# A change to a kernel

A Trainium2 kernel in raw Bass. Each change is traced through the code before it is run; then its result is given, and at the end why.

## The inputs

The reference program's inputs, by name, type and shape:

~~~text
L0_attn_x: float32 [4, 512, 128]
L0_attn_Wq: float32 [128, 128]
L0_attn_bq: float32 [128]
L0_attn_Wk: float32 [2, 128, 128]
L0_attn_bk: float32 [2, 128]
L0_attn_Wv: float32 [2, 128, 128]
L0_attn_bv: float32 [2, 128]
L0_attn_Wo: float32 [128, 128]
L0_attn_bo: float32 [128]
L0_attn_ln_g: float32 [128]
L0_attn_ln_b: float32 [128]
L0_ffn_gate_w: float32 [32, 128]
L0_ffn_gate_bias: float32 [32]
L0_ffn_expert_gate: float32 [32, 64, 128]
L0_ffn_expert_up: float32 [32, 64, 128]
L0_ffn_expert_down: float32 [32, 128, 64]
L0_ffn_shared_gate: float32 [128, 128]
L0_ffn_shared_up: float32 [128, 128]
L0_ffn_shared_down: float32 [128, 128]
L1_attn_W_up: float32 [128, 128]
L1_attn_W_v: float32 [128, 128]
L1_attn_W_proj: float32 [128, 128]
L1_attn_identity: float32 [128]
L1_attn_W_scan_raw: float32 [128, 128]
L1_ffn_gate_w: float32 [8, 128]
L1_ffn_gate_b: float32 [8]
L1_ffn_w1: float32 [8, 128, 512]
L1_ffn_b1: float32 [8, 512]
L1_ffn_w2: float32 [8, 512, 128]
L1_ffn_b2: float32 [8, 128]
~~~

## The kernel

This version passes the check below. Parts that the changes do not touch are left out, as marked.

~~~python
from contextlib import ExitStack
import numpy as np
import concourse.bass as bass
from concourse import mybir
F32 = mybir.dt.float32
BF16 = mybir.dt.bfloat16
F32R = mybir.dt.float32r
ALU = mybir.AluOpType
ACT = mybir.ActivationFunctionType
AX_X = mybir.AxisListType.X
P = 128
B, N = 4, 512
TB = N // P
NT = B * TB
E0, I0 = 32, 64
PAIRS = E0 * I0 // P
GROUPS, GE = 4, 8
TOP0 = 8
E1, H1 = 8, 512
HC = H1 // P
HEADS, HD = 16, 8
LANES, LD = 4, 32
LEVELS = 9
PAD = N // 2
LN_EPS = 1e-5
RMS_EPS = 1e-8
ROUTED = 2.5
FAR = -2.0 ** 127
EXP_LN = "natural_log_exp_and_others"
SHARED = 23500
POLAR = [(8.51425808, -25.281576, 18.7673094), (4.2570752, -3.16016629, 0.586476766),
# ... lines 32 to 36 left out
POLAR_PER_BATCH = len(POLAR) // B
POLAR_AT = 5
BQ, LN_G, LN_B, IDENTITY, BK = 0, 1, 2, 3, 4
N_COLS = 6
BV, BO = 0, 2 * P
N_ROWS = 3 * P
UNITS = PAIRS + 1
RING = 3
def item(n):
    return B + n
def downs(n):
    return n // PAIRS * UNITS + 1 + n % PAIRS + 1
def after(engine, semaphore, value):
    if not isinstance(value, int) or value > 0:
        engine.wait_ge(semaphore, value)
def build(nc, x_d, cols_d, rows_d, gate0_bias_d, gate1_bias_d, attn_w_d, gate0_d, wg_d, wu_d, wd_d,
          scan_raw_d, l1_w_d, gate1_d, w1_d, b1_d, w2_d, b2_d, out_d):
    ctx = ExitStack()
    with ctx:
        def sb(name, shape, dt=F32):
            return ctx.enter_context(nc.sbuf_tensor(name, shape, dt))
        def sem(name):
            return ctx.enter_context(nc.semaphore(name))
        shared = sb("shared", [P, SHARED])
        used = {0: 0, 1: 0}
        def carve(layer, shape):
            size = int(np.prod(shape[1:]))
            v = shared[:, used[layer]:used[layer] + size]
            used[layer] += size
            assert used[layer] <= SHARED
            dims = "abcdef"[:len(shape) - 1]
            if len(dims) > 1:
                v = v.rearrange(f"p ({' '.join(dims)}) -> p {' '.join(dims)}", **dict(zip(dims, shape[1:])))
            return v
        bank = [ctx.enter_context(nc.psum_tensor(f"bank{k}", [P, 512], F32)) for k in range(8)]
        G, U, GB, AT, Y, MISC = (0, 1), (2, 3), 4, 5, 6, 7
# ... lines 73 to 78 left out
        l1_w = sb("l1_w", [P, 3, P])
# ... lines 80 to 82 left out
        b2 = sb("b2", [E1, P])
# ... lines 84 to 87 left out
        xnT = sb("xnT", [P, B * N])
        xn1 = sb("xn1", [P, TB, P])
        state_ext = sb("state_ext", [P, B, TB + 1, P])
        x_tok = state_ext[:, :, 1:]
# ... lines 92 to 169 left out
        gate1 = sb("gate1", [P, NT, E1])
        left_tok = sb("left_tok", [P, B, TB, P])
        def at(start, shape):
            used[1] = start
            return carve(1, shape)
        mix = at(768, [P, 2, TB, LANES, LANES, LD])
        mix2 = at(5120, [P, 2, TB, LANES, 2, LD])
# ... lines 177 to 183 left out
        HT = NT // 2
        ecmp = at(13716, [P, HT, E1, E1])
        lsub = carve(1, [P, HT, E1])
        lexp = carve(1, [P, HT, E1])
        erank = carve(1, [P, HT, E1])
        emask = carve(1, [P, HT, E1])
        probs1 = carve(1, [P, HT, E1])
        z_sq = at(15268, [P, 2, TB, LANES, LD + 1])
        hT = at(16804, [P, HC, N])
        gate1T = at(16804, [P, B * N])[0:E1]
        acc = at(18852, [P, NT, P])
        qvT = at(7296, [P, B, N])
        v1T = at(16804, [P, B, N])
        score = bank[6][:, 0:2 * TB * LANES * LANES].rearrange("p (a j l m) -> p a j l m", a=2, j=TB, l=LANES)
        smax = sb("smax", [P, 2, TB, LANES])
        ssum = sb("ssum", [P, 2, TB, LANES])
        z_ms = sb("z_ms", [P, 2, TB, LANES])
        z_ln = sb("z_ln", [P, 2, TB, LANES])
        z_r = sb("z_r", [P, 2, TB, LANES])
        UP = (3, 4, 5, 3)
        FREE = (3, 4, 5, 7)
        S = {}
        def s(name):
            if name not in S:
                S[name] = sem(name)
            return S[name]
        for name in (
# ... lines 211 to 217 left out
            "at_pow s_mul s_done polar_ai_done polar_a_mm polar_gx_cp polar_ab_done polar_a2_mm polar_b_done "
            "polar_x_mm polar_x_cp l1_stat l1_var l1_pow l1_norm x1T_mm x1T_cp log1_mm log1_cp lsub_done "
            "lexp_done gate1_done g1T_mm g1T_cp acc_mm uptok_mm ld_identity ld_left0 ld_left1 ld_left2 ld_left3 state_mm sumT_cp "
            "left_tok_cp sum_done prod_done last_prod score_done smax_done ssub_done sexp_done ssum_done v_mm "
            "mix_done mix2_done z_done zsq_done zms_done zln_done "
            "zr_done zn_done xtok_done ffn_up ffn_relu ffn_down ffn_gated ffn_acc qT_mm v1_mm "
            "v1_cp qv_done yp_mm gl1_done o_mul o_done route1_step acc_done  ecmp_zero "
        ).split():
            s(name)
        block = ctx.enter_context(nc.Block())
        LD_ATTN, LD_L1 = 16 * 3, 16 * 5
        IDENT_READY, CONSTS = 3, 6
        @block.sync
        def _(sp):
            xv = x_d.rearrange("b (j p) c -> p b j c", p=P)
            for b in range(B):
                sp.dma_start(x[:, b * TB:(b + 1) * TB, :], xv[:, b]).then_inc(s(f"ld_x{b}"), 16)
            sp.dma_start(gate0_w[:], gate0_d).then_inc(s("ld_gate0"), 16)
            sp.dma_start(gate0_bias[:], gate0_bias_d.partition_broadcast(P)).then_inc(s("ld_gate0"), 16)
            sp.dma_start(wg[:, 0], wg_d[:, 0]).then_inc(s("ld_first"), 16)
            sp.dma_start(wu[:, 0], wu_d[:, 0]).then_inc(s("ld_first"), 16)
            sp.dma_start(polar_x[:], scan_raw_d).then_inc(s("ld_scan"), 16)
            sp.dma_start(wg[:, 1:5], wg_d[:, 1:5]).then_inc(s("ld_next"), 16)
            sp.dma_start(wu[:, 1:5], wu_d[:, 1:5]).then_inc(s("ld_next"), 16)
            sp.dma_start(attn_w[:], attn_w_d).then_inc(s("ld_attn"), 16)
            sp.dma_start(cols[:], cols_d).then_inc(s("ld_attn"), 16)
            sp.dma_start(rows[:], rows_d[0:N_ROWS].partition_broadcast(P)).then_inc(s("ld_attn"), 16)
            sp.dma_start(wg[:, 5:], wg_d[:, 5:]).then_inc(s("ld_wg"), 16)
            sp.dma_start(wu[:, 5:], wu_d[:, 5:]).then_inc(s("ld_wu"), 16)
            sp.dma_start(wd[:], wd_d).then_inc(s("ld_wd"), 16)
            sp.dma_start(l1_w[:], l1_w_d).then_inc(s("ld_l1"), 16)
            sp.dma_start(gate1_w[:], gate1_d).then_inc(s("ld_l1"), 16)
            sp.dma_start(gate1_bias[:], gate1_bias_d.partition_broadcast(P)).then_inc(s("ld_l1"), 16)
            sp.dma_start(b1[:], b1_d).then_inc(s("ld_l1"), 16)
            for b in range(B):
                sp.dma_start(state_ext[:, b, 0], rows_d[3 * P:4 * P].partition_broadcast(P)).then_inc(s("ld_identity"), 16)
            sp.dma_start(b2[:], b2_d).then_inc(s("ld_l1"), 16)
            sp.dma_start(w2[:, 0], w2_d[:, 0]).then_inc(s("ld_w2_0"), 16)
            sp.wait_ge(s("w_lo_done"), 10)
            sp.dma_start(w1, w1_d.rearrange("e p (u m) h -> p e u m h", m=2)).then_inc(s("ld_w1"), 16)
            def shift(k):
                b, d = k % B, 1 << k // B
                sp.wait_ge(s("xtok_done"), k + 1)
                if d == 1:
                    sp.dma_start(left_tok[d:P - 15, b], state_ext[0:P - 16, b, 1:TB + 1]).then_inc(s(f"ld_left{b}"), 16)
                    sp.dma_start(left_tok[P - 15:P, b], state_ext[P - 16:P - 1, b, 1:TB + 1]).then_inc(s(f"ld_left{b}"), 16)
                elif d < P:
                    sp.dma_start(left_tok[d:P, b], state_ext[0:P - d, b, 1:TB + 1]).then_inc(s(f"ld_left{b}"), 16)
                if d < P:
                    sp.dma_start(left_tok[0:d, b], state_ext[P - d:P, b, 0:TB]).then_inc(s(f"ld_left{b}"), 16)
                else:
                    j = d // P
                    sp.dma_start(left_tok[:, b, 0:j], state_ext[:, b, 0:1].broadcast_to([P, j, P])).then_inc(s(f"ld_left{b}"), 16)
                    sp.dma_start(left_tok[:, b, j:TB], state_ext[:, b, 1:TB + 1 - j]).then_inc(s(f"ld_left{b}"), 16)
            sp.wait_ge(s("ld_identity"), 16 * B)
            for k in range(LEVELS * B):
                shift(k)
                e, blk = divmod(k, B)
                if blk == 3 and e < E1 - 1:
                    after(sp, s("ffn_down"), e * B)
                    sp.dma_start(w2[:, (e + 1) % 2], w2_d[:, e + 1]).then_inc(s(f"ld_w2_{(e + 1) % 2}"), 16)
            ov = out_d.rearrange("b (j p) c -> p b j c", p=P)
            for b in range(B):
                sp.wait_ge(s("o_done"), b + 1)
                sp.dma_start(ov[:, b], x[:, b * TB:(b + 1) * TB, :]).then_inc(s("st_out"), 16)
            sp.wait_ge(s("st_out"), 16 * B)
        @block.gpsimd
        def _(pool):
# ... lines 286 to 313 left out
            def split_weights(m, w, units, n):
                g.tensor_copy(wgu_hi[:, m, units], w[:, units]).then_inc(s("w_hi_done"), 1)
                pool.wait_ge(s("w_hi_done"), n + 1)
                g.tensor_tensor(wgu_lo[:, m, units], w[:, units], wgu_hi[:, m, units], ALU.subtract).then_inc(s("w_lo_done"), 1)
            def token_rest(b):
                pool.wait_ge(s("xnT_hi_cp"), b + 1)
                part = slice(b * N, (b + 1) * N)
                g.tensor_tensor(xnT_lo[:, part], xnT[:, part], xnT_hi[:, part], ALU.subtract).then_inc(s("xnT_lo_done"), 1)
# ... lines 322 to 404 left out
                g.tensor_tensor(sum_tok[:, b % 2], left_tok[:, b], x_tok[:, b], ALU.add).then_inc(s("sum_done"), 1)
# ... lines 406 to 423 left out
            def scale_z(k, b):
                pool.wait_ge(s("zr_done"), k + 1)
                pool.wait_ge(s("xtok_done"), B + k)
                g.tensor_tensor(zn[:].rearrange("p j (l d) -> p j l d", l=LANES),
                                z[:, b % 2].rearrange("p j (l d) -> p j l d", l=LANES),
                                z_r[:, b % 2].unsqueeze(3).broadcast_to([P, TB, LANES, LD]), ALU.mult).then_inc(s("zn_done"), 1)
            def new_state(k, b):
                pool.wait_ge(s("zn_done"), k + 1)
                g.tensor_tensor(x_tok[:, b], zn[:], left_tok[:, b], ALU.add).then_inc(s("xtok_done"), 1)
            def slot(k, b, this=True, before=True, before2=True, ahead=True):
                if before:
                    halve_mix(k - 1, (b - 1) % B)
                    add_lanes(k - 1, (b - 1) % B)
                if before2:
                    scale_z(k - 2, (b - 2) % B)
                    new_state(k - 2, (b - 2) % B)
                if ahead:
                    sum_inputs(k + 1, (b + 1) % B)
                    last_product(k + 1, (b + 1) % B)
            def level(lev):
                for j in range(B):
                    slot(lev * B + (j + 1), (j + 1) % B)
# ... lines 446 to 454 left out
            for lev in range(1, LEVELS - 1):
                level(lev)
            top = LEVELS - 1
            slot(top * B + 1, 1)
            slot(top * B + 2, 2)
            slot(top * B + 3, 3, ahead=False)
            slot(top * B + 4, 0, this=False, ahead=False)
            slot(top * B + 5, 1, this=False, before=False, ahead=False)
        @block.tensor
        def _(pe):
            def mm(out, lhsT, rhs, start=True, stop=True):
                return nc.tensor.matmul(out, lhsT, rhs, start=start, stop=stop)
            def tr(out, in_, idm=None):
                return nc.tensor.transpose(out, in_, ident[:] if idm is None else idm)
            pe.wait_ge(s("const"), IDENT_READY)
# ... lines 470 to 542 left out
            def down(n):
                pe.wait_ge(s("h0_done"), n + 1)
                p = n % PAIRS
                mm(bank[Y][:], wd[:, 1 + p], h0[:, n % RING], False, p == PAIRS - 1).then_inc(s("dn_mm"), 1)
# ... lines 547 to 564 left out
            def turn_state(b):
                pe.wait_ge(s("state_done"), b + 1)
                tr(bank[AT][:, 0:P], state_o[:, 0:P]).then_inc(s("stT_mm"), 1)
            def state_output(b):
                pe.wait_ge(s("stT_cp"), b + 1)
                mm(bank[AT][:, 0:P], stateT[:], wo_c[:]).then_inc(s("so_mm"), 1)
# ... lines 571 to 624 left out
            def extras(b, p):
                if p == 0 and b > 0:
                    key_values(b)
                elif p == 2:
                    states(b)
                elif p == 3 and b > 0:
                    silu_y_tokens(b - 1)
                elif p == 5:
                    turn_state(b)
                elif p == 6:
                    state_output(b)
                elif p == 8:
                    attend(b, 0)
                elif p == 9:
                    attend(b, 1)
                elif p == 10 and b == B - 1:
                    router_logits(0)
                elif p == 14 and b > 0:
                    pe.wait_ge(s("polar_x_cp"), POLAR_PER_BATCH * (b + 1))
                    tokens_to_channels(b - 1, MISC)
                elif p == 15 and b > 0:
                    pe.wait_ge(s("ld_l1"), LD_L1)
                    scan_input(b - 1, MISC)
                if p == 15 and b < B - 1:
                    gates_to_rows(b + 1)
                polar_products(b, p)
# ... lines 651 to 666 left out
                    gate_rows(n)
                    if p == 2:
                        down_shared(b)
                    if n >= 2:
                        down(n - 2)
                    extras(b, p)
            def gated_biases():
                pe.wait_ge(s("ffn_acc"), (E1 - 1) * B)
                for b in range(B):
                    for j in range(TB):
                        last = tr(bank[FREE[b]][0:E1, j * P:(j + 1) * P], gate1[:, b * TB + j])
                    last.then_inc(s("g1T_mm"), 1)
                for b in range(B):
                    pe.wait_ge(s("g1T_cp"), b + 1)
                    for j in range(TB):
                        t = b * TB + j
                        last = mm(bank[FREE[b]][:, j * P:(j + 1) * P], gate1T[:, t * P:(t + 1) * P], b2[:])
                    last.then_inc(s("acc_mm"), 1)
            def sum_channels(k, b):
                pe.wait_ge(s("sum_done"), k + 1)
                if k == 0:
                    pe.wait_ge(s("silu_done"), item(B * PAIRS))
                after(pe, s("sumT_cp"), k)
                for j in range(TB):
                    last = tr(bank[0][:, j * P:(j + 1) * P], sum_tok[:, b % 2, j])
                last.then_inc(s("state_mm"), 1)
            def values(k, b):
                pe.wait_ge(s("sumT_cp"), k + 1)
                if k == 0:
                    pe.wait_ge(s("gu_done"), item(B * PAIRS))
                    pe.wait_ge(s("polar_x_cp"), len(POLAR))
                after(pe, s("mix_done"), k)
                for j in range(TB):
                    last = mm(bank[2][:, j * P:(j + 1) * P], sumT[:, b % 2, j * P:(j + 1) * P], polar_x[:])
                last.then_inc(s("v_mm"), 1)
            def expert_up(e, blk, c):
                if c == 0:
                    pe.wait_ge(s("x1lo_done"), blk + 1)
                    pe.wait_ge(s("w1_lo_done"), e + 1)
                if (e, blk, c) == (0, 0, 0):
                    pe.wait_ge(s("h0_done"), B * PAIRS)
                    pe.wait_ge(s("gate1_done"), 1)
                if c == HC - 1:
                    pe.wait_ge(s("ffn_relu"), (e * B + blk) * HC + 1)
                u, m = 2 * e + c // 2, c % 2
                tokens = slice(blk * N, (blk + 1) * N)
                mm(bank[UP[c]][:], wgu_hi[:, m, u], xnT_lo[:, tokens], True, False)
                mm(bank[UP[c]][:], wgu_hi[:, m, u], xnT_hi[:, tokens], False, False)
                mm(bank[UP[c]][:], wgu_lo[:, m, u], xnT_hi[:, tokens], False, True).then_inc(s("ffn_up"), 1)
            def expert_down(e, blk, tiles):
                n = e * B + blk
                if 0 in tiles:
                    pe.wait_ge(s("ffn_relu"), (n + 1) * HC)
                    if blk == 0:
                        pe.wait_ge(s(f"ld_w2_{e % 2}"), e // 2 * 16 + 16)
                    after(pe, s("ffn_gated"), n * TB)
                    after(pe, s("ffn_acc"), n - B)
                    if n == 0:
                        pe.wait_ge(s("route1_step"), 7 + 2)
                for j in tiles:
                    for c in range(HC):
                        last = mm(bank[7][:, j * P:(j + 1) * P], hT[:, c, j * P:(j + 1) * P],
                                  w2[:, e % 2, c], c == 0, c == HC - 1)
                if TB - 1 in tiles:
                    last.then_inc(s("ffn_down"), 1)
            def slot(k, b, this=True, ahead=True, up=None, down=None, then=None):
                if this:
                    values(k, b)
                if down:
                    expert_down(*down, range(TB))
                if then:
                    then()
                if up:
                    expert_up(*up, 0)
                    expert_up(*up, 1)
                if ahead:
                    sum_channels(k + 1, (b + 1) % B)
                if up:
                    expert_up(*up, 2)
                    expert_up(*up, 3)
            down(B * PAIRS - 2)
            sum_channels(0, 0)
            down(B * PAIRS - 1)
            silu_y_tokens(B - 1)
            values(0, 0)
            sum_channels(1, 1)
            tokens_to_channels(B - 1, MISC)
# ... lines 754 to 757 left out
            expert_up(0, 0, 1)
            sum_channels(2, 2)
            expert_up(0, 0, 2)
            expert_up(0, 0, 3)
            for k in range(2, E1 * B + 2):
                n = k - 2
                slot(k, k % B, up=divmod(n + 1, B) if n + 1 < E1 * B else None, down=divmod(n, B))
            slot(LEVELS * B - 2, B - 2, then=gated_biases)
            slot(LEVELS * B - 1, B - 1, ahead=False)
            pe.wait_ge(s("ffn_acc"), (E1 - 1) * B)
            pe.wait_ge(s("acc_done"), B)
            for b in range(B):
                mm(bank[FREE[b]][:], l1_w[:, 1], xnT[:, b * N:(b + 1) * N]).then_inc(s("v1_mm"), 1)
            pe.wait_ge(s("mix_done"), LEVELS * B)
            pe.wait_ge(s("prod_done"), LEVELS * B)
            def final_state(b):
                pe.wait_ge(s("xtok_done"), LEVELS * B + b + 1)
                for j in range(TB):
                    last = tr(bank[b][:, j * P:(j + 1) * P], x_tok[:, b, j])
                last.then_inc(s("qT_mm"), 1)
            def project(b):
                pe.wait_ge(s("qv_done"), b + 1)
                for j in range(TB):
                    last = mm(bank[b][:, j * P:(j + 1) * P], qvT[:, b, j * P:(j + 1) * P], l1_w[:, 2])
                last.then_inc(s("yp_mm"), 1)
            final_state(0)
            for b in range(1, B):
# ... lines 785 to 788 left out
        def _(act):
# ... lines 790 to 799 left out
            def channels_out0(b):
                act.wait_ge(s("xnT_mm"), b + 1)
                k = (GB, MISC)[b % 2]
                a.copy(xnT[:, b * N:(b + 1) * N], bank[k][:]).then_inc(s("xnT_cp"), 1)
                a.copy(xnT_hi[:, b * N:(b + 1) * N], bank[k][:]).then_inc(s("xnT_hi_cp"), 1)
            def token_sums_out(b):
                act.wait_ge(s("gram_mm"), b + 1)
                a.copy(gram[:, b], bank[(Y, AT)[b % 2]][:, 0:P + 1]).then_inc(s("gram_cp"), 1)
# ... lines 808 to 825 left out
            def silu_gate(i):
                act.wait_ge(s("g_mm"), i + 1)
                after(act, s("gu_done"), i - 1)
                a.activation(silu_g[:, i % 2], bank[G[i % 2]][:], ACT.Silu).then_inc(s("silu_done"), 1)
# ... lines 830 to 842 left out
            def turned_state_out(b):
                act.wait_ge(s("stT_mm"), b + 1)
                a.copy(stateT[:], bank[AT][:, 0:P]).then_inc(s("stT_cp"), 1)
            def state_output_out(b):
                act.wait_ge(s("so_mm"), b + 1)
                a.copy(state_o[:, P:2 * P], bank[AT][:, 0:P]).then_inc(s("so_cp"), 1)
# ... lines 849 to 861 left out
            def scan_input_out(b, k):
                act.wait_ge(s("uptok_mm"), b + 1)
                a.copy(x_tok[:, b].rearrange("p j c -> p (j c)"), bank[k][:]).then_inc(s("xtok_done"), 1)
            def extras(b, p):
                if p == 2 and b > 0:
                    silu_y(b - 1)
                elif p == 5:
                    turned_state_out(b)
                elif p == 6:
                    state_output_out(b)
                elif p == 8:
                    attended_out(b, 0)
                elif p == 9:
                    attended_out(b, 1)
                elif p == 12:
                    a.preload_act_table_set(EXP_LN)
                    if b > 0:
                        norm_roots("l1_var", "l1_pow", b - 1, 2)
                    attention_roots(b)
                    if b == B - 1:
                        router_exp(0)
                elif p == 14 and b > 0:
                    channels_out(b - 1, MISC)
                elif p == 15 and b > 0:
                    scan_input_out(b - 1, MISC)
                if p == 15 and b < B - 1:
                    gates_out0(b + 1)
            def router_exp(half):
                act.wait_ge(s("lsub_done"), half + 1)
                a.activation(lexp[:], lsub[:], ACT.Exp).then_inc(s("lexp_done"), 1)
            def gates_out0(b):
                act.wait_ge(s("g0T_mm"), b + 1)
                a.copy(gate0T[:, b * N:(b + 1) * N], bank[MISC if b == 0 else AT][:].bitcast(BF16)[0:3 * E0, 0:N]).then_inc(s("g0T_cp"), 1)
            silu_gate(2)
            silu_gate(3)
# ... lines 897 to 899 left out
            for b in range(B):
                for p in range(PAIRS):
                    n = b * PAIRS + p
                    if n >= 2:
                        silu_gate(item(n))
                    extras(b, p)
            def gates_out():
                for b in range(B):
                    act.wait_ge(s("g1T_mm"), b + 1)
                    a.copy(gate1T[:, b * N:(b + 1) * N], bank[FREE[b]][0:E1, :]).then_inc(s("g1T_cp"), 1)
            def sum_in(k, b):
                act.wait_ge(s("state_mm"), k + 1)
                a.copy(sumT[:, b % 2], bank[0][:]).then_inc(s("sumT_cp"), 1)
            def left_out(k, b):
                act.wait_ge(s(f"ld_left{b}"), 32 * (k // B + 1) + 16)
                after(act, s("prod_done"), k)
                a.copy(bank[1][:], left_tok[:, b].rearrange("p j c -> p (j c)")).then_inc(s("left_tok_cp"), 1)
            def expo(k, b):
                act.wait_ge(s("ssub_done"), k + 1)
                a.activation(sexp[:, b % 2], ssub[:, b % 2], ACT.Exp, scale=float(LD) ** -0.5).then_inc(s("sexp_done"), 1)
            def square(k, b):
                act.wait_ge(s("ssum_done"), k + 1)
                a.activation(z_sq[:, b % 2, :, :, LD], ssum[:, b % 2], ACT.Square, scale=(LD * RMS_EPS) ** 0.5).then_inc(s("zsq_done"), 1)
                act.wait_ge(s("z_done"), k + 1)
                a.activation(z_sq[:, b % 2, :, :, 0:LD], z[:, b % 2].rearrange("p j (l d) -> p j l d", l=LANES),
                             ACT.Square).then_inc(s("zsq_done"), 1)
            def rsqrt(k, b):
                act.wait_ge(s("zms_done"), k + 1)
                for lane in range(LANES):
                    a.activation(z_ln[:, b % 2, :, lane], z_ms[:, b % 2, :, lane], ACT.Ln,
                                 scale=float((1 + lane) ** 2) / LD).then_inc(s("zln_done"), 1)
                act.wait_ge(s("zln_done"), LANES * (k + 1))
                a.activation(z_r[:, b % 2], z_ln[:, b % 2], ACT.Exp, scale=-0.5).then_inc(s("zr_done"), 1)
            def relu(e, blk, c):
                act.wait_ge(s("ffn_up"), (e * B + blk) * HC + c + 1)
                after(act, s("ffn_down"), e * B + blk)
                a.activation(hT[:, c], bank[UP[c]][:], ACT.Relu, bias=b1[:, e, c:c + 1]).then_inc(s("ffn_relu"), 1)
            def gated(e, blk):
                n = e * B + blk
                act.wait_ge(s("gate1_done"), blk // 2 + 1)
                act.wait_ge(s("ffn_down"), n + 1)
                for j in range(TB):
                    t, y = blk * TB + j, bank[7][:, j * P:(j + 1) * P]
                    a.activation(acc[:, t] if e == 0 else y, y, ACT.Copy, scale=gate1[:, t, e:e + 1]).then_inc(s("ffn_gated"), 1)
            def slot(k, b, this=True, before=True, ahead=True, up=None, down=None, then=None):
                if ahead:
                    left_out(k + 1, (b + 1) % B)
                if this:
                    expo(k, b)
                if before:
                    square(k - 1, (b - 1) % B)
                if then:
                    then()
                if down:
                    gated(*down)
                if up:
                    relu(*up, 0)
                    relu(*up, 1)
                if before:
                    rsqrt(k - 1, (b - 1) % B)
                if ahead:
                    sum_in(k + 1, (b + 1) % B)
                if up:
                    relu(*up, 2)
                    relu(*up, 3)
            act.wait_ge(s("silu_done"), item(B * PAIRS))
            left_out(0, 0)
            sum_in(0, 0)
            silu_y(B - 1)
            a.preload_act_table_set(EXP_LN)
            left_out(1, 1)
            expo(0, 0)
# ... lines 972 to 981 left out
            relu(0, 0, 1)
            sum_in(2, 2)
            relu(0, 0, 2)
            relu(0, 0, 3)
            for k in range(2, E1 * B + 2):
                n = k - 2
                slot(k, k % B, up=divmod(n + 1, B) if n + 1 < E1 * B else None, down=divmod(n, B))
            slot(LEVELS * B - 2, B - 2, then=gates_out)
            slot(LEVELS * B - 1, B - 1, ahead=False)
            top = LEVELS - 1
            for b in range(B):
                act.wait_ge(s("v1_mm"), b + 1)
                a.copy(v1T[:, b], bank[FREE[b]][:]).then_inc(s("v1_cp"), 1)
            slot(top * B + 4, 0, this=False, ahead=False)
            for b in range(B):
                act.wait_ge(s("acc_done"), b + 1)
                a.activation(acc[:, b * TB:(b + 1) * TB], acc[:, b * TB:(b + 1) * TB], ACT.Silu).then_inc(s("gl1_done"), 1)
        @block.vector
        def _(dve):
            v = nc.vector
            tt, ts, stt = v.tensor_tensor, v.tensor_scalar, v.scalar_tensor_tensor
            def layer_norm(b, stat, var):
                layer_norm_stats(b, stat)
                layer_norm_moments(b, stat, var)
# ... lines 1006 to 1010 left out
            def layer_norm_moments(b, stat, var):
# ... lines 1012 to 1016 left out
                dve.wait_ge(s(stat), 2 * b + 2)
                ts(ln_var[:, t0:t0 + TB], ln_mv[:, t0:t0 + TB, 1], LN_EPS, None, ALU.add).then_inc(s(var), 1)
            def normalise(b, out_tile, pow_, norm):
                t0 = b * TB
# ... lines 1021 to 1035 left out
            STEPS = 20
# ... lines 1037 to 1192 left out
            def extras(b, p):
                if p == 0:
                    key_values_out(b)
                elif p == 2:
                    states_out(b)
                elif p == 4 and b > 0:
                    gate_tokens(b - 1)
                elif p == 6 and b > 0:
                    dve.wait_ge(s("x1_done"), b)
                    layer_norm_stats(b - 1, "l1_stat")
                elif p == 7 and b > 0:
                    layer_norm_moments(b - 1, "l1_stat", "l1_var")
                elif p == 10:
                    attention_stats(b)
                elif p == 11:
                    attention_moments(b)
                if b == B - 1:
                    if p == 11:
                        route1_logits(0)
                    elif p == 12:
                        route1_compare(0, range(0, E1 // 2))
                    elif p == 13:
                        route1_compare(0, range(E1 // 2, E1))
                    elif p == 14:
                        route1_ranks(0)
                    elif p == 15:
                        route1_gates(0)
                else:
                    if p == 1:
                        route_groups(b + 1)
                    elif p == 3:
                        route_tops(b + 1)
                    elif p == 5:
                        route_masks(b + 1)
                    elif p == 8:
                        route_ranks(b + 1)
                    elif p == 9:
                        route_best(b + 1)
                    elif p == 12:
                        route_weights(b + 1)
                    elif p == 13:
                        route_gates(b + 1)
                    elif p == 14:
                        route_parts(b + 1)
                polar_step(b, p)
# ... lines 1238 to 1243 left out
                v.tensor_reduce(lmax[:], logits1[:], AX_X, ALU.max).then_inc(s("route1_step"), 1)
# ... lines 1245 to 1262 left out
                v.tensor_reduce(erank[:], ecmp[:], AX_X, ALU.add).then_inc(s("route1_step"), 1)
                dve.wait_ge(s("lexp_done"), half + 1)
                v.tensor_reduce(lsum[:], lexp[:], AX_X, ALU.add).then_inc(s("route1_step"), 1)
                dve.wait_ge(s("route1_step"), n + 3)
                ts(emask[:], erank[:], 2.0, None, ALU.is_lt).then_inc(s("route1_step"), 1)
            def route1_gates(half):
                tiles, n = slice(half * HT, (half + 1) * HT), 7 * half
                dve.wait_ge(s("route1_step"), n + 4)
                v.reciprocal(lrec[:], lsum[:]).then_inc(s("route1_step"), 1)
                dve.wait_ge(s("route1_step"), n + 6)
                tt(probs1[:], lexp[:], lrec[:].unsqueeze(2).broadcast_to([P, HT, E1]), ALU.mult).then_inc(s("route1_step"), 1)
                dve.wait_ge(s("route1_step"), n + 7)
                tt(gate1[:, tiles], probs1[:], emask[:], ALU.mult).then_inc(s("gate1_done"), 1)
# ... lines 1276 to 1286 left out
            def products(k, b):
                dve.wait_ge(s("left_tok_cp"), k + 1)
                left = bank[1][:].rearrange("p (j l d) -> p j l d", j=TB, l=LANES).unsqueeze(3)
                right = x_tok[:, b].rearrange("p j (m d) -> p j m d", m=LANES)[:, :, 0:LANES - 1].unsqueeze(2)
                tt(prod[b % 2][:, :, :, 0:LANES - 1], left.broadcast_to([P, TB, LANES, LANES - 1, LD]),
                   right.broadcast_to([P, TB, LANES, LANES - 1, LD]), ALU.mult).then_inc(s("prod_done"), 1)
            def scores(k, b):
                dve.wait_ge(s("prod_done"), k + 1)
                dve.wait_ge(s("last_prod"), k + 1)
                v.tensor_reduce(score[:, b % 2], prod[b % 2][:], AX_X, ALU.add).then_inc(s("score_done"), 1)
            def score_max(k, b):
                dve.wait_ge(s("score_done"), k + 1)
                v.tensor_reduce(smax[:, b % 2], score[:, b % 2], AX_X, ALU.max).then_inc(s("smax_done"), 1)
            def softmax_shift(k, b):
                dve.wait_ge(s("smax_done"), k + 1)
                tt(ssub[:, b % 2], score[:, b % 2], smax[:, b % 2].unsqueeze(3).broadcast_to([P, TB, LANES, LANES]),
                   ALU.subtract).then_inc(s("ssub_done"), 1)
            def square_sum(k, b):
                dve.wait_ge(s("zsq_done"), 2 * k + 2)
                v.tensor_reduce(z_ms[:, b % 2], z_sq[:, b % 2], AX_X, ALU.add).then_inc(s("zms_done"), 1)
            def exp_sum(k, b):
                dve.wait_ge(s("sexp_done"), k + 1)
                v.tensor_reduce(ssum[:, b % 2], sexp[:, b % 2], AX_X, ALU.add).then_inc(s("ssum_done"), 1)
            def mix_values(k, b):
                dve.wait_ge(s("v_mm"), k + 1)
                dve.wait_ge(s("sexp_done"), k + 1)
                values = bank[2][:].rearrange("p (j m d) -> p j m d", j=TB, m=LANES).unsqueeze(2)
                tt(mix[:, b % 2], sexp[:, b % 2].unsqueeze(4).broadcast_to([P, TB, LANES, LANES, LD]),
                   values.broadcast_to([P, TB, LANES, LANES, LD]), ALU.mult).then_inc(s("mix_done"), 1)
            def expert_sum(e, blk):
                n = e * B + blk
                if e > 0:
                    dve.wait_ge(s("ffn_gated"), TB * (n + 1))
                    part = acc[:, blk * TB:(blk + 1) * TB].rearrange("p j c -> p (j c)")
                    tt(part, part, bank[7][:], ALU.add).then_inc(s("ffn_acc"), 1)
            def slot(k, b, this=True, before=True, summed=None):
                prev = (k - 1, (b - 1) % B)
                if this:
                    products(k, b)
                if summed:
                    expert_sum(*summed)
                if this:
                    scores(k, b)
                    score_max(k, b)
                    softmax_shift(k, b)
                if this:
                    exp_sum(k, b)
                    mix_values(k, b)
                if before:
                    square_sum(*prev)
            def last_batch_out():
                dve.wait_ge(s("x1T_mm"), B - 1)
                normalise(B - 1, lambda j: xn1[:, j], "l1_pow", "l1_norm")
# ... lines 1340 to 1351 left out
            route1_compare(1, range(E1))
            slot(2, 2)
            route1_ranks(1)
            route1_gates(1)
            for k in range(3, E1 * B + 2):
                slot(k, k % B, summed=divmod(k - 3, B))
            for k in range(2, B):
                slot((LEVELS - 1) * B + k, k, summed=(E1 - 1, B - 1) if k == 2 else None)
                if k == B - 1:
                    dve.wait_ge(s("ffn_acc"), (E1 - 1) * B)
                    for b in range(B):
                        dve.wait_ge(s("acc_mm"), b + 1)
                        ab = acc[:, b * TB:(b + 1) * TB].rearrange("p j c -> p (j c)")
                        tt(ab, ab, bank[FREE[b]][:], ALU.add).then_inc(s("acc_done"), 1)
            def gate_state(b):
                dve.wait_ge(s("v1_cp"), b + 1)
                dve.wait_ge(s("qT_mm"), b + 1)
                tt(qvT[:, b], v1T[:, b], bank[b][:], ALU.mult).then_inc(s("qv_done"), 1)
            gate_state(0)
            gate_state(1)
            slot(LEVELS * B, 0, this=False)
            def output(b):
                dve.wait_ge(s("yp_mm"), b + 1)
                dve.wait_ge(s("gl1_done"), b + 1)
                gb = acc[:, b * TB:(b + 1) * TB].rearrange("p j c -> p (j c)")
                tt(gb, bank[b][:], gb, ALU.mult).then_inc(s("o_mul"), 1)
                dve.wait_ge(s("o_mul"), b + 1)
                xb = x[:, b * TB:(b + 1) * TB].rearrange("p j c -> p (j c)")
                tt(xb, xb, gb, ALU.add).then_inc(s("o_done"), 1)
            gate_state(2)
            output(0)
            gate_state(3)
            for b in range(1, B):
                output(b)
_OUT_SHAPE = (B, N, P)
def kernel(**inputs):
    import numpy as np
    import concourse.bacc as bacc
    from concourse.bass_utils import run_bass_kernel_spmd as run
    w = {k: np.asarray(v) for k, v in inputs.items()}
    swap = lambda m: np.swapaxes(m, -1, -2)
    def experts_in(shared, experts):
        rows = np.concatenate([shared, experts.reshape(E0 * I0, P)]).reshape(PAIRS + 1, P, P)
        return rows.transpose(2, 0, 1)
    down = np.concatenate([swap(w["L0_ffn_shared_down"])[None],
                           swap(w["L0_ffn_expert_down"]).reshape(PAIRS, P, P)])
    arrays = {
        "x": w["L0_attn_x"],
        "cols": np.stack([w["L0_attn_bq"], w["L0_attn_ln_g"], w["L0_attn_ln_b"], w["L1_attn_identity"], *w["L0_attn_bk"]], 1),
        "rows": np.concatenate([w["L0_attn_bv"].reshape(-1), w["L0_attn_bo"], w["L1_attn_identity"]]),
        "gate0_bias": w["L0_ffn_gate_bias"],
        "gate1_bias": w["L1_ffn_gate_b"],
        "attn_w": np.stack([w["L0_attn_Wq"], *w["L0_attn_Wk"], *w["L0_attn_Wv"], w["L0_attn_Wo"]], 1),
        "gate0": swap(w["L0_ffn_gate_w"]),
        "wg": experts_in(w["L0_ffn_shared_gate"], w["L0_ffn_expert_gate"]),
        "wu": experts_in(w["L0_ffn_shared_up"], w["L0_ffn_expert_up"]),
        "wd": down.transpose(1, 0, 2),
        "scan_raw": w["L1_attn_W_scan_raw"],
        "l1_w": np.stack([swap(w["L1_attn_W_up"]), swap(w["L1_attn_W_v"]), swap(w["L1_attn_W_proj"])], 1),
        "gate1": swap(w["L1_ffn_gate_w"]),
        "w1": w["L1_ffn_w1"].reshape(E1, P, HC, P),
        "b1": w["L1_ffn_b1"].reshape(E1, HC, P).transpose(2, 0, 1),
        "w2": w["L1_ffn_w2"].reshape(E1, HC, P, P).transpose(2, 0, 1, 3),
        "b2": w["L1_ffn_b2"],
    }
    nc = bacc.Bacc("TRN2", target_bir_lowering=False, num_devices=1)
    feed, args = {}, []
    for name, value in arrays.items():
        value = np.ascontiguousarray(value)
        feed[f"in_{name}"] = value
        args.append(nc.dram_tensor(f"in_{name}", value.shape, mybir.dt.from_np(value.dtype), kind="ExternalInput").ap())
    args.append(nc.dram_tensor("out", _OUT_SHAPE, F32, kind="ExternalOutput").ap())
    build(nc, *args)
    return run(nc, [feed], core_ids=[0]).results[0]["out"]
~~~

## The check

Each version is built for the chip and then run in the instruction-level simulator with its race detector on. The run must end, and the outputs must be finite and agree with the reference within bounds. A version can fail by a data race, a semaphore race, a deadlock, NaN or inf, wrong values, a read of memory that it has not written, or a refusal by the build. The simulator fills memory that was never written with NaN and refuses most reads of bytes that still belong to an earlier tile. The race detector takes semaphore waits and drains, with what follows from them, as order. Queue order serves between TensorE's matmuls and transposes, except in the row-tile case below; on another engine it does not order a compute instruction's write after an earlier compute instruction's read, whatever the distance. It also counts as data races, when nothing orders them, two engines on one PSUM bank and 32-partition quadrant, reads included; two matmuls from different row tiles of one tiling mode into one bank and quadrant; and two Pool instructions in which different Q7 cores both read or both write the same 16 partitions, the cores being counted from each operand's start partition. A wait on an engine's compute instruction covers its earlier compute instructions. Most reads of SBUF or PSUM bytes last written under another tensor's name are refused, padding included.

## Change 1, to the kernel above

~~~diff
--- before.py
+++ after.py
@@ -190,7 +190,7 @@
         probs1 = carve(1, [P, HT, E1])
         z_sq = at(15268, [P, 2, TB, LANES, LD + 1])
         hT = at(16804, [P, HC, N])
-        gate1T = at(16804, [P, B * N])[0:E1]
+        gate1T = at(13716, [P, N])[0:E1]
         acc = at(18852, [P, NT, P])
         qvT = at(7296, [P, B, N])
         v1T = at(16804, [P, B, N])
@@ -201,7 +201,7 @@
         z_ln = sb("z_ln", [P, 2, TB, LANES])
         z_r = sb("z_r", [P, 2, TB, LANES])
         UP = (3, 4, 5, 3)
-        FREE = (3, 4, 5, 7)
+        V1 = (3, 4, 5, 4)
         S = {}
         def s(name):
             if name not in S:
@@ -221,7 +221,7 @@
             "left_tok_cp sum_done prod_done last_prod score_done smax_done ssub_done sexp_done ssum_done v_mm "
             "mix_done mix2_done z_done zsq_done zms_done zln_done "
             "zr_done zn_done xtok_done ffn_up ffn_relu ffn_down ffn_gated ffn_acc qT_mm v1_mm "
-            "v1_cp qv_done yp_mm gl1_done o_mul o_done route1_step acc_done  ecmp_zero "
+            "v1_cp qv_done yp_mm gl1_done o_mul o_done route1_step acc_done ecmp_zero last_mix2 last_z last_zn last_state "
         ).split():
             s(name)
         block = ctx.enter_context(nc.Block())
@@ -458,8 +458,8 @@
             slot(top * B + 1, 1)
             slot(top * B + 2, 2)
             slot(top * B + 3, 3, ahead=False)
-            slot(top * B + 4, 0, this=False, ahead=False)
-            slot(top * B + 5, 1, this=False, before=False, ahead=False)
+            scale_z(top * B + 2, 2)
+            new_state(top * B + 2, 2)
         @block.tensor
         def _(pe):
             def mm(out, lhsT, rhs, start=True, stop=True):
@@ -670,23 +670,29 @@
                     if n >= 2:
                         down(n - 2)
                     extras(b, p)
-            def gated_biases():
-                pe.wait_ge(s("ffn_acc"), (E1 - 1) * B)
-                for b in range(B):
-                    for j in range(TB):
-                        last = tr(bank[FREE[b]][0:E1, j * P:(j + 1) * P], gate1[:, b * TB + j])
-                    last.then_inc(s("g1T_mm"), 1)
-                for b in range(B):
-                    pe.wait_ge(s("g1T_cp"), b + 1)
-                    for j in range(TB):
-                        t = b * TB + j
-                        last = mm(bank[FREE[b]][:, j * P:(j + 1) * P], gate1T[:, t * P:(t + 1) * P], b2[:])
-                    last.then_inc(s("acc_mm"), 1)
+            def turn_gates(k, b):
+                pe.wait_ge(s("sumT_cp"), k + 2)
+                pe.wait_ge(s("gate1_done"), 2)
+                for j in range(TB):
+                    last = tr(bank[0][0:E1, j * P:(j + 1) * P], gate1[:, b * TB + j])
+                last.then_inc(s("g1T_mm"), 1)
+            def gated_biases(b):
+                pe.wait_ge(s("g1T_cp"), b + 1)
+                for j in range(TB):
+                    last = mm(bank[0][:, j * P:(j + 1) * P], gate1T[:, j * P:(j + 1) * P], b2[:])
+                last.then_inc(s("acc_mm"), 1)
+            def second_values(b):
+                if b == 0:
+                    pe.wait_ge(s("ffn_relu"), E1 * B * HC)
+                elif b == B - 1:
+                    pe.wait_ge(s("v1_cp"), V1.index(V1[b]) + 1)
+                mm(bank[V1[b]][:], l1_w[:, 1], xnT[:, b * N:(b + 1) * N]).then_inc(s("v1_mm"), 1)
             def sum_channels(k, b):
                 pe.wait_ge(s("sum_done"), k + 1)
                 if k == 0:
                     pe.wait_ge(s("silu_done"), item(B * PAIRS))
                 after(pe, s("sumT_cp"), k)
+                after(pe, s("acc_done"), k - (E1 - 1) * B - 2)
                 for j in range(TB):
                     last = tr(bank[0][:, j * P:(j + 1) * P], sum_tok[:, b % 2, j])
                 last.then_inc(s("state_mm"), 1)
@@ -729,21 +735,25 @@
                                   w2[:, e % 2, c], c == 0, c == HC - 1)
                 if TB - 1 in tiles:
                     last.then_inc(s("ffn_down"), 1)
-            def slot(k, b, this=True, ahead=True, up=None, down=None, then=None):
-                if this:
-                    values(k, b)
+            def slot(k, b, up=None, down=None, v1=(), turn=None):
+                values(k, b)
+                if down and down[0] == E1 - 1:
+                    gated_biases(down[1])
                 if down:
                     expert_down(*down, range(TB))
-                if then:
-                    then()
                 if up:
                     expert_up(*up, 0)
                     expert_up(*up, 1)
-                if ahead:
-                    sum_channels(k + 1, (b + 1) % B)
+                for n in v1[:2]:
+                    second_values(n)
+                sum_channels(k + 1, (b + 1) % B)
                 if up:
                     expert_up(*up, 2)
                     expert_up(*up, 3)
+                for n in v1[2:]:
+                    second_values(n)
+                if turn is not None:
+                    turn_gates(k, turn)
             down(B * PAIRS - 2)
             sum_channels(0, 0)
             down(B * PAIRS - 1)
@@ -761,17 +771,18 @@
             expert_up(0, 0, 3)
             for k in range(2, E1 * B + 2):
                 n = k - 2
-                slot(k, k % B, up=divmod(n + 1, B) if n + 1 < E1 * B else None, down=divmod(n, B))
-            slot(LEVELS * B - 2, B - 2, then=gated_biases)
-            slot(LEVELS * B - 1, B - 1, ahead=False)
-            pe.wait_ge(s("ffn_acc"), (E1 - 1) * B)
-            pe.wait_ge(s("acc_done"), B)
-            for b in range(B):
-                mm(bank[FREE[b]][:], l1_w[:, 1], xnT[:, b * N:(b + 1) * N]).then_inc(s("v1_mm"), 1)
-            pe.wait_ge(s("mix_done"), LEVELS * B)
-            pe.wait_ge(s("prod_done"), LEVELS * B)
+                turn = n + 1 - (E1 - 1) * B
+                slot(k, k % B, up=divmod(n + 1, B) if n + 1 < E1 * B else None, down=divmod(n, B),
+                     v1=(0, 1, 2) if n + 1 == E1 * B else (), turn=turn if 0 <= turn < B else None)
+            slot(LEVELS * B - 2, B - 2, v1=(B - 1,))
+            values(LEVELS * B - 1, B - 1)
             def final_state(b):
-                pe.wait_ge(s("xtok_done"), LEVELS * B + b + 1)
+                if b < B - 1:
+                    pe.wait_ge(s("xtok_done"), LEVELS * B + b + 1)
+                else:
+                    pe.wait_ge(s("last_state"), 1)
+                read, count = (("sumT_cp", LEVELS * B), ("prod_done", LEVELS * B), ("mix_done", LEVELS * B), ("v1_cp", 1))[b]
+                pe.wait_ge(s(read), count)
                 for j in range(TB):
                     last = tr(bank[b][:, j * P:(j + 1) * P], x_tok[:, b, j])
                 last.then_inc(s("qT_mm"), 1)
@@ -903,10 +914,14 @@
                     if n >= 2:
                         silu_gate(item(n))
                     extras(b, p)
-            def gates_out():
-                for b in range(B):
-                    act.wait_ge(s("g1T_mm"), b + 1)
-                    a.copy(gate1T[:, b * N:(b + 1) * N], bank[FREE[b]][0:E1, :]).then_inc(s("g1T_cp"), 1)
+            def gates_out(b):
+                act.wait_ge(s("g1T_mm"), b + 1)
+                after(act, s("acc_mm"), b)
+                a.copy(gate1T, bank[0][0:E1, :]).then_inc(s("g1T_cp"), 1)
+            def second_values_out(b):
+                act.wait_ge(s("ffn_down"), E1 * B)
+                act.wait_ge(s("v1_mm"), b + 1)
+                a.copy(v1T[:, b], bank[V1[b]][:]).then_inc(s("v1_cp"), 1)
             def sum_in(k, b):
                 act.wait_ge(s("state_mm"), k + 1)
                 a.copy(sumT[:, b % 2], bank[0][:]).then_inc(s("sumT_cp"), 1)
@@ -920,7 +935,10 @@
             def square(k, b):
                 act.wait_ge(s("ssum_done"), k + 1)
                 a.activation(z_sq[:, b % 2, :, :, LD], ssum[:, b % 2], ACT.Square, scale=(LD * RMS_EPS) ** 0.5).then_inc(s("zsq_done"), 1)
-                act.wait_ge(s("z_done"), k + 1)
+                if k < LEVELS * B - 1:
+                    act.wait_ge(s("z_done"), k + 1)
+                else:
+                    act.wait_ge(s("last_z"), 1)
                 a.activation(z_sq[:, b % 2, :, :, 0:LD], z[:, b % 2].rearrange("p j (l d) -> p j l d", l=LANES),
                              ACT.Square).then_inc(s("zsq_done"), 1)
             def rsqrt(k, b):
@@ -941,27 +959,24 @@
                 for j in range(TB):
                     t, y = blk * TB + j, bank[7][:, j * P:(j + 1) * P]
                     a.activation(acc[:, t] if e == 0 else y, y, ACT.Copy, scale=gate1[:, t, e:e + 1]).then_inc(s("ffn_gated"), 1)
-            def slot(k, b, this=True, before=True, ahead=True, up=None, down=None, then=None):
-                if ahead:
-                    left_out(k + 1, (b + 1) % B)
-                if this:
-                    expo(k, b)
-                if before:
-                    square(k - 1, (b - 1) % B)
-                if then:
-                    then()
+            def slot(k, b, up=None, down=None, v1=(), turn=None):
+                left_out(k + 1, (b + 1) % B)
+                expo(k, b)
+                square(k - 1, (b - 1) % B)
                 if down:
                     gated(*down)
                 if up:
                     relu(*up, 0)
                     relu(*up, 1)
-                if before:
-                    rsqrt(k - 1, (b - 1) % B)
-                if ahead:
-                    sum_in(k + 1, (b + 1) % B)
+                rsqrt(k - 1, (b - 1) % B)
+                sum_in(k + 1, (b + 1) % B)
                 if up:
                     relu(*up, 2)
                     relu(*up, 3)
+                for n in v1:
+                    second_values_out(n)
+                if turn is not None:
+                    gates_out(turn)
             act.wait_ge(s("silu_done"), item(B * PAIRS))
             left_out(0, 0)
             sum_in(0, 0)
@@ -985,17 +1000,20 @@
             relu(0, 0, 3)
             for k in range(2, E1 * B + 2):
                 n = k - 2
-                slot(k, k % B, up=divmod(n + 1, B) if n + 1 < E1 * B else None, down=divmod(n, B))
-            slot(LEVELS * B - 2, B - 2, then=gates_out)
-            slot(LEVELS * B - 1, B - 1, ahead=False)
-            top = LEVELS - 1
+                turn = n + 1 - (E1 - 1) * B
+                slot(k, k % B, up=divmod(n + 1, B) if n + 1 < E1 * B else None, down=divmod(n, B),
+                     v1=(0, 1, 2) if n + 1 == E1 * B else (), turn=turn if 0 <= turn < B else None)
+            k = LEVELS * B - 1
+            slot(k - 1, B - 2, v1=(B - 1,))
             for b in range(B):
-                act.wait_ge(s("v1_mm"), b + 1)
-                a.copy(v1T[:, b], bank[FREE[b]][:]).then_inc(s("v1_cp"), 1)
-            slot(top * B + 4, 0, this=False, ahead=False)
-            for b in range(B):
-                act.wait_ge(s("acc_done"), b + 1)
+                act.wait_ge(s("ffn_acc"), (E1 - 2) * B + b + 1)
                 a.activation(acc[:, b * TB:(b + 1) * TB], acc[:, b * TB:(b + 1) * TB], ACT.Silu).then_inc(s("gl1_done"), 1)
+            a.preload_act_table_set(EXP_LN)
+            square(k - 1, B - 2)
+            expo(k, B - 1)
+            rsqrt(k - 1, B - 2)
+            square(k, B - 1)
+            rsqrt(k, B - 1)
         @block.vector
         def _(dve):
             v = nc.vector
@@ -1319,10 +1337,17 @@
                     dve.wait_ge(s("ffn_gated"), TB * (n + 1))
                     part = acc[:, blk * TB:(blk + 1) * TB].rearrange("p j c -> p (j c)")
                     tt(part, part, bank[7][:], ALU.add).then_inc(s("ffn_acc"), 1)
+            def bias_sum(blk):
+                dve.wait_ge(s("acc_mm"), blk + 1)
+                part = acc[:, blk * TB:(blk + 1) * TB].rearrange("p j c -> p (j c)")
+                dve.wait_ge(s("ffn_acc"), (E1 - 3) * B + blk + 1)
+                tt(part, part, bank[0][:], ALU.add).then_inc(s("acc_done"), 1)
             def slot(k, b, this=True, before=True, summed=None):
                 prev = (k - 1, (b - 1) % B)
                 if this:
                     products(k, b)
+                if 0 <= k - (E1 - 1) * B - 2 < B:
+                    bias_sum(k - (E1 - 1) * B - 2)
                 if summed:
                     expert_sum(*summed)
                 if this:
@@ -1355,21 +1380,10 @@
             route1_gates(1)
             for k in range(3, E1 * B + 2):
                 slot(k, k % B, summed=divmod(k - 3, B))
-            for k in range(2, B):
-                slot((LEVELS - 1) * B + k, k, summed=(E1 - 1, B - 1) if k == 2 else None)
-                if k == B - 1:
-                    dve.wait_ge(s("ffn_acc"), (E1 - 1) * B)
-                    for b in range(B):
-                        dve.wait_ge(s("acc_mm"), b + 1)
-                        ab = acc[:, b * TB:(b + 1) * TB].rearrange("p j c -> p (j c)")
-                        tt(ab, ab, bank[FREE[b]][:], ALU.add).then_inc(s("acc_done"), 1)
             def gate_state(b):
                 dve.wait_ge(s("v1_cp"), b + 1)
                 dve.wait_ge(s("qT_mm"), b + 1)
                 tt(qvT[:, b], v1T[:, b], bank[b][:], ALU.mult).then_inc(s("qv_done"), 1)
-            gate_state(0)
-            gate_state(1)
-            slot(LEVELS * B, 0, this=False)
             def output(b):
                 dve.wait_ge(s("yp_mm"), b + 1)
                 dve.wait_ge(s("gl1_done"), b + 1)
@@ -1378,11 +1392,42 @@
                 dve.wait_ge(s("o_mul"), b + 1)
                 xb = x[:, b * TB:(b + 1) * TB].rearrange("p j c -> p (j c)")
                 tt(xb, xb, gb, ALU.add).then_inc(s("o_done"), 1)
+            slot(LEVELS * B - 2, B - 2, summed=(E1 - 1, B - 1))
+            k, b = LEVELS * B - 1, B - 1
+            products(k, b)
+            gate_state(0)
+            scores(k, b)
+            score_max(k, b)
+            softmax_shift(k, b)
+            square_sum(k - 1, b - 1)
+            exp_sum(k, b)
+            mix_values(k, b)
+            dve.wait_ge(s("mix_done"), k + 1)
+            dve.wait_ge(s("z_done"), k - 1)
+            tt(mix2[:, b % 2].rearrange("p j l m d -> p (j l) (m d)"),
+               mix[:, b % 2, :, :, 0:2].rearrange("p j l m d -> p (j l) (m d)"),
+               mix[:, b % 2, :, :, 2:4].rearrange("p j l m d -> p (j l) (m d)"), ALU.add).then_inc(s("last_mix2"), 1)
+            dve.wait_ge(s("last_mix2"), 1)
+            dve.wait_ge(s("zn_done"), k - 1)
+            m = mix2[:, b % 2].rearrange("p j l m d -> p (j l) m d")
+            zb = z[:, b % 2].rearrange("p j (l d) -> p (j l) d", l=LANES)
+            tt(zb, m[:, :, 0], m[:, :, 1], ALU.add).then_inc(s("last_z"), 1)
+            gate_state(1)
+            output(0)
+            square_sum(k, b)
+            output(1)
             gate_state(2)
-            output(0)
+            dve.wait_ge(s("zr_done"), k + 1)
+            dve.wait_ge(s("last_z"), 1)
+            tt(zb, zb, z_r[:, b % 2].rearrange("p j l -> p (j l)").unsqueeze(2).broadcast_to([P, TB * LANES, LD]),
+               ALU.mult).then_inc(s("last_zn"), 1)
+            dve.wait_ge(s("last_zn"), 1)
+            dve.wait_ge(s("last_prod"), k + 1)
+            dve.wait_ge(s("sum_done"), k + 1)
+            tt(x_tok[:, b], z[:, b % 2], left_tok[:, b], ALU.add).then_inc(s("last_state"), 1)
+            output(2)
             gate_state(3)
-            for b in range(1, B):
-                output(b)
+            output(3)
 _OUT_SHAPE = (B, N, P)
 def kernel(**inputs):
     import numpy as np
~~~

### Trace

1. Hunks, in diff order.
 - `gate1T` becomes `at(13716, [P, N])[0:E1]`, one block wide. It now overlays `ecmp`, no longer `hT`.
 - `FREE` is removed and `V1 = (3, 4, 5, 4)` is added.
 - New semaphores: `last_mix2`, `last_z`, `last_zn`, `last_state`.
 - Pool tail: the slots top*B+4 and +5 are replaced by `scale_z`/`new_state` for k=34.
 - PE: adds `turn_gates`, a per-block `gated_biases(b)` on bank 0, `second_values`, and a wait on `acc_done` in `sum_channels`. `slot` is rewritten and the tail reordered. `final_state` gets its own waits.
 - ACT: `gates_out(b)` and `second_values_out(b)` are new. `square` waits on `last_z` for k=35. Slot and tail are rewritten.
 - DVE: `bias_sum` is added inside slots. The last mix, z, zn and state are done on DVE, and the outputs are interleaved.

2. Constants: B=4, TB=4, HC=4, E1=8, LEVELS=9. Thus E1*B=32, LEVELS*B=36 and (E1-1)*B=28. SBUF does not grow, since `gate1T` stays in `shared`.

3. `gate1T` bytes. `ecmp` has 8*8*8=512 columns, 13716..14228; `gate1T` has 512, the same range. Could ACT write while DVE still reads `ecmp`? `turn_gates` waits `gate1_done` >= 2. The second gate product follows a wait `route1_step` n+7, which lies past the `erank` reduce that reads `ecmp`. ACT waits `g1T_mm`, so it is after that. Closed. Some carves between are left out, so other overlays of that range cannot be checked.

4. Gate turning, first trip. PE loop: n=k-2, turn=n+1-28, so turn=0..3 at k=29..32. In slot(29), `sum_channels(30)` fills bank 0, and `turn_gates(29, 0)` waits `sumT_cp` >= 31, which is the completion of `sum_in(30)`. It then writes bank 0, partitions 0..7. ACT `gates_out(0)` waits `g1T_mm` 1 and reads it. PE slot(30) calls `gated_biases(0)`, which waits `g1T_cp` 1 and writes bank 0. For later blocks the overwrite of `gate1T` waits `acc_mm` b. Ordered both ways.

5. `bias_sum`. DVE slot runs it for `0 <= k - (E1 - 1) * B - 2 < B`, i.e. k=30, 31, 32, 33. At k=30 it waits `acc_mm` 1 and `ffn_acc` 5*4+0+1=21. `expert_sum` raises `ffn_acc` to (e-1)*4+blk+1, so 21 is block (6,0), n=24, summed at k=27. Does `expert_sum(7, 0)` at k=31 read a half-written `acc`? In slot(30) `score_max` waits `score_done` 31, whose producer follows `bias_sum` on DVE; that wait covers the earlier write. No fault there.

6. Reuse of bank 0 after `bias_sum`. The added line is `after(pe, s("acc_done"), k - (E1 - 1) * B - 2)`, i.e. k-30.
 - `sum_channels(30)`: 0, no wait.
 - `sum_channels(31)`, called in slot(30): waits 1, given by `bias_sum(0)` in DVE slot(30). That needs only `acc_mm` 1, issued earlier on PE, and `products(30)`.
 - `sum_channels(33)`: waits 3, from DVE slot(32).
 - `sum_channels(34)`, called in slot(33): waits 4, from `bias_sum(3)` in DVE slot(33).
 - `sum_channels(35)`, called in slot(34): waits 35-30=5.

7. Is there a fifth increment of `acc_done`? The old place, `tt(ab, ab, bank[FREE[b]][:], ALU.add).then_inc(s("acc_done"), 1)`, is removed. The only printed increment left is in `bias_sum`. DVE slot(34) gives k-30=4, and `4 < B` is false. For k=35 DVE does not call `slot` at all. The total is 4. The passing version raised it exactly B times in printed lines, and its waits topped out at B; no printed line suggests another source.

8. Is `sum_channels(35)` really reached? The tail has `slot(LEVELS * B - 2, B - 2, v1=(B - 1,))`, k=34. The new PE `slot` calls `sum_channels(k + 1, (b + 1) % B)` unconditionally, with no `ahead`. `after` emits a wait for any positive int, so PE executes `wait_ge(acc_done, 5)` with the semaphore at 4 for ever.

9. What follows from it. PE never issues the transposes of k=35, so `state_mm` stays at 35. ACT slot(34) stops in `sum_in(35)` at `wait_ge(state_mm, 36)`. `values(35)` is not issued, so `v_mm` stays at 35 and DVE stops at the latest in `mix_values(35)`. `o_done` is never raised, and SP stops before the stores. No path releases PE.

10. Does PE get that far? Slot(33): `gated_biases(3)`, `expert_down(7, 3)` waits `ffn_relu` 128, `ffn_gated` 124, `ffn_acc` 27. DVE reaches 27 at k=33 with n=30. `second_values(0)` waits `ffn_relu` 128, so banks 3, 4, 5 have been read. In slot(34), `second_values(3)` waits `v1_cp` `V1.index(4)+1`=2; ACT gives that at the end of its slot(33) after `ffn_down` 32. No earlier stop is seen.

11. Possible race before the hang. `v1T` overlays `hT`, but `second_values_out` waits `ffn_down` 32, the last read of `hT`. Bank 4 is rewritten only after its copy. `gate_state(0)` needs `qT_mm`, issued after PE's stop, so DVE halts there. The location of `prod` against `qvT` is left out, and that write is never reached.

12. Remaining tail. ACT waits `ffn_acc` 24+b+1 before Silu, which matches block (7,b). `final_state` waits match banks 0..3: `sumT_cp` 36, `prod_done` 36, `mix_done` 36, `v1_cp` 1. The DVE chain links each step to the next by a wait, on `last_mix2`, `last_z`, `last_zn`. All of it lies beyond the hang. `halve_mix` and `add_lanes` are partly left out and decide nothing here.

13. Weighing. The bank 0 handshake holds for k=31..34, then asks for a fifth `acc_done` when only four exist. It is independent of schedule, and nothing found earlier fails. The forecast is that the run will hang in PE slot(34).

Verdict before the run: it deadlocks (chance of passing: 3 in 100).

### Result

The version deadlocked.

~~~text
DeadlockException: Deadlock detected!
simulate(): machine quiescent with 15 timeline(s) still parked — deadlock:
  Core 0: PE is stuck at I-3749 (Matmult, kernel.py:468): acc_done (Sem244) is 4 and must be >= 5. Everything found on this core that adds to it has run; DVE I-7197 (TensorTensor, kernel.py:1344) is the last in program order.
  Core 0: DVE is stuck at I-7236 (TensorTensor, kernel.py:1386): qT_mm (Sem235) is 0 and must be >= 1. PE I-3764 (Matmult, kernel.py:468) would add 1, but comes 13 instructions after I-3749, where PE is stuck; 3 more instructions would add to it.
  Core 0: PL is stuck at I-988 (EventSemaphore, just before kernel.py:427): zr_done (Sem227) is 34 and must be >= 35. ACT I-5429 (Activation, kernel.py:950) would add 1, but comes 16 instructions after I-5404, where ACT is stuck; 1 more instruction would add to it.
  Core 0: ACT is stuck at I-5404 (TensorCopy, kernel
~~~

## Trying a fix

Step 7 found it: PE's message, `acc_done` at 4 where 5 is demanded, is the unbounded `k - (E1 - 1) * B - 2` at k=35. The repair must cap that count at the B increments `bias_sum` makes. DVE's `qT_mm` and Pool's `zr_done` waits follow; ACT's entry is cut.

~~~diff
--- before.py
+++ after.py
@@ -693,5 +693,5 @@
                     pe.wait_ge(s("silu_done"), item(B * PAIRS))
                 after(pe, s("sumT_cp"), k)
-                after(pe, s("acc_done"), k - (E1 - 1) * B - 2)
+                after(pe, s("acc_done"), min(k - (E1 - 1) * B - 2, B))
                 for j in range(TB):
                     last = tr(bank[0][:, j * P:(j + 1) * P], sum_tok[:, b % 2, j])
~~~

At k=35 PE now waits for `acc_done` 4, which the last read of bank 0 by `bias_sum` raises; waits at k=31 to 34 stay unchanged. No tile or increment is added. The printed tail traces through without a cycle. The remaining risk is the tail the hang hid: `gate_state(0)` now writes `qvT` before `scores(35)`, and the tile beneath it is left out, likely the idle half of `prod`. Chance of passing: 86 in 100.

The patched version passed the check.

The patched version passed, which confirms that the count was the only thing stopping the run; it was not run on a chip. The patch cures the fault: at k=35 PE waits for the increment of `bias_sum(3)`, the last bias read of bank 0. Nothing of the change is given up, and no other printed wait needs the cap. That `qvT` lies over the idle half of `prod` remains a guess at left-out lines.

## Why change 1 failed

The rule, a wait above the sum of all increments is never met, follows from the code and the message. Before the change the biases went through the `FREE` banks, `sum_channels` needed, after k=0, only `sumT_cp` for bank 0, and PE's wait on `acc_done` was the constant `B`. A chip would hang too: the Trainium skill's page on debugging hangs lists unsatisfiable semaphore waits as a cause.

The trace in hindsight. The forecast was right, and by the right cause. Steps 6 to 8 decided it. Step 11's halt in `gate_state(0)` on `qT_mm` is confirmed by the message, and so is step 10's finding that PE gets as far as slot(34).

One false detail, in step 6: "That needs only `acc_mm` 1, issued earlier on PE, and `products(30)`". `bias_sum(0)` also waits for `ffn_acc` (8-3)*4+0+1 = 21, as step 5 had counted; it is met at k=27, so nothing changes.

Step 3 left overlays by unprinted carves open and step 11 the place of `prod`. The patched version keeps both layouts and passed the check, which settles them for the simulator only.

To carry over. When a change adds a semaphore wait whose value is a function of the loop index, compute its highest value over all calls, tail calls included, and compare it with the sum of all the increments that the producers make.
